# A change to a kernel

A Trainium2 kernel in raw Bass. Each change is traced through the code before it is run; then its result is given, and at the end why.

## The inputs

From the reference program:

~~~python
kernel_name = 'mk_flamingo_gated_d2_seqx_r8_8a50b4'
~~~

The reference program's inputs, by name, type and shape:

~~~text
x: float32 [8, 128, 128]
ctx_1024: float32 [8, 128, 128]
mask_Bx1xSxS2_ik1: int32 [8, 1, 128, 128]
mask_BxS2_if1: int32 [8, 128]
g_xattn: float32 [2]
g_ffn: float32 [2]
L0_xattn_w_out: float32 [128, 128]
L0_xattn_b_out: float32 [128]
L0_ffn_gate_w1: float32 [128, 128]
L0_ffn_gate_b1: float32 [128]
L0_ffn_gate_w2: float32 [8, 128]
L0_ffn_gate_b2: float32 [8]
L0_ffn_W1: float32 [512, 128]
L0_ffn_b1: float32 [512]
L0_ffn_W2: float32 [128, 512]
L0_ffn_b2: float32 [128]
L0_ffn_TW1: float32 [8, 512, 128]
L0_ffn_Tb1: float32 [8, 512]
L0_ffn_TW2: float32 [8, 128, 512]
L0_ffn_Tb2: float32 [8, 128]
L1_xattn_Wq_w: float32 [128, 128]
L1_xattn_Wq_b: float32 [128]
L1_xattn_Wk_w: float32 [128, 128]
L1_xattn_Wk_b: float32 [128]
L1_xattn_Wv_w: float32 [128, 128]
L1_xattn_Wv_b: float32 [128]
L1_ffn_w_router: float32 [16, 128]
L1_ffn_gate_up_proj: float32 [16, 128, 512]
L1_ffn_down_proj: float32 [16, 256, 128]
L1_ffn_w_gate: float32 [256, 128]
L1_ffn_w_up: float32 [256, 128]
L1_ffn_w_down: float32 [128, 256]
~~~

## The kernel

This version passes the check below. Parts that the changes do not touch are left out, as marked.

~~~python
from contextlib import ExitStack
import concourse.bass as bass
from concourse import mybir
ALU = mybir.AluOpType
ACT = mybir.ActivationFunctionType
F32 = mybir.dt.float32
BF16 = mybir.dt.bfloat16
I32 = mybir.dt.int32
U32 = mybir.dt.uint32
X = mybir.AxisListType.X
P = 128
MASKED_L0 = -1.0e22
# ... lines 13 to 17 left out
def flamingo_gated_blocks(nc, a, out):
    B, S, D = a["x"].shape
    HEADS = 16
    HD = D // HEADS
    E0, F0, _ = a["L0_ffn_TW1"].shape
    FC = F0 // P
    RO = P // E0
    E1, _, F1X2 = a["L1_ffn_gate_up_proj"].shape
    F1 = F1X2 // 2
    C1 = F1 // P
    assert S == P and D == P and B == 8 and HD * HEADS == D
    SCALE = float(D) ** -0.5
    HG = 4
    HB = HD + 1
    VAL_STEP = P + HB
# ... lines 33 to 38 stand in the diff
    FILL_ROWS = 8
    FILLS = REGION * E1 // (P * FILL_ROWS) + 1
    TURNS = 3
# ... lines 42 to 44 left out
    with ctx:
# ... lines 46 to 51 left out
        bank = score_banks + [pair_T[:, 0:512], pair_T[:, 512:1024]] + [ps(f"bank{i}") for i in range(5, 8)]
        sorted_rows = nc.dram_tensor("sorted_rows", (E1 * REGION + P, ROW), F32, kind="Internal").ap()
# ... lines 54 to 59 left out
        mW2T = early[:, 0:32, :].rearrange("p (b c) (q r) -> p b c q r", b=B, r=RO)
        w_t = sb("w_t", [P, 19, P])
        WO, GW1, WK, WV, W1, W2, WQ, WG, WU, WD = 0, 1, 2, 3, 4, 8, 12, 13, 15, 17
        w_small = sb("w_small", [P, 2, P])
        gate2T = sb("gate2T", [P, E0])
        routerT = sb("routerT", [P, E1])
# ... lines 66 to 68 left out
        tgate = sb("tgate", [P, 4])
        b_g1 = sb("b_g1", [P, 1])
        b_q = sb("b_q", [P, 1])
# ... lines 72 to 75 left out
        tb2 = sb("tb2", [E0 + 1, D])
# ... lines 77 to 80 left out
        ident = sb("ident", [P, P])
        ident_b = sb("ident_b", [P, P], BF16)
        before = sb("before", [P, P], BF16)
        ones_b = sb("ones_b", [P, P], BF16)
# ... lines 85 to 88 left out
        eps = sb("eps", [P, 1])
        minus_half = sb("minus_half", [P, 1])
        empty_rows = sb("empty_rows", [P, FILL_ROWS, ROW])
        expert_no = sb("expert_no", [P, E1])
        expert_high = sb("expert_high", [P, E1])
# ... lines 94 to 100 left out
        pad_b = sb("pad_b", [P, B, P], BF16)
        cT = sb("cT", [P, B, P])
        kT = sb("kT", [P, B, P])
        vh = sb("vh", [P, B, D])
        xn = sb("xn", [P, B, D])
        xnT = sb("xnT", [P, B, P])
# ... lines 107 to 118 left out
        mv = sb("mv", [P, 4, B, 2])
        var_ln = sb("var_ln", [P, B])
        rstd = sb("rstd", [P, 4, B])
# ... lines 122 to 124 left out
        g_rows = sb("g_rows", [E0 + 1, B, P])
# ... lines 126 to 128 left out
        uT = tw1[:, :, :].rearrange("p (b c) t -> p b c t", b=B)
        q1T = [sb(f"q1T{i}", [P, P]) for i in range(2)]
        p1 = c
        p1T = [sb(f"p1T{i}", [P, P]) for i in range(2)]
        neg_max1 = sb("neg_max1", [P, B])
        den1 = sb("den1", [P, B])
        rden1 = sb("rden1", [P, B])
        logit_max = sb("logit_max", [P, B])
        score = sb("score", [P, B])
        tmp_be = sb("tmp_be", [P, B, E1])
        choice = sb("choice", [P, B])
        rank = sb("rank", [P, B])
        one_hot_b = sb("one_hot_b", [P, B, E1], BF16)
        slot_i = sb("slot_i", [P, B], I32)
        count = sb("count", [P, E1])
# ... lines 144 to 146 left out
        first = sb("first", [P, E1])
        first_rows = sb("first_rows", [P, E1])
        end = sb("end", [P, E1])
        begun = sb("begun", [P, EXTRAS, E1])
# ... lines 151 to 157 left out
        x_rows = sb("x_rows", [P, B, ROW])
# ... lines 159 to 168 left out
        LOADS = [(0, 2), (2, 5), (5, E1)]
        SHARED = [(0, 0, 2, 3), (1, 0, 4, 5), (0, 1, 6, 7), (1, 1, 0, 1)]
        SHARED_OUT = (2, 3, 4, 5, 6, 7, 0, 1)
        xs_in = [sb(f"xs_in{i}", [P, D]) for i in range(2)]
        token_x = sb("token_x", [P, 1], I32)
        names = """gates_loaded x_loaded0 x_loaded1 x_loaded2 c_loaded0 c_loaded1 c_loaded2 mask_loaded0 mask_loaded1 mask_turned0 mask_turned1 w_loaded small_loaded in_turn0 in_turn1 in_turn2
            vector_step scalar_step pool_step
            ident_made consts_bf16 consts_made eps_made empty_made heads_made spread_made tanh_made
            bq_scaled wout_scaled x_plus_bout vh_scaled pad_copied pad_made mask_made
            var_ready rstd_ready rstd1_ready xn_written rows_T rows_T_out_v rows_T_out_s
            pre_ready pre_out_v pre_out_s keys_made vals_made
# ... lines 180 to 186 stand in the diff
            tiles_loaded0 tiles_loaded1 tiles_loaded2 extras_loaded tile_copied w_copied tile_T tile_T_out tile_gate tile_up tile_silu tile_act
            tile_y y_ready scatter_begun all_scattered x_scattered y_scattered0 y_scattered1 y_scattered2 y_scattered3""".split()
        sem = {n: ctx.enter_context(nc.semaphore(n)) for n in names}
# ... lines 190 to 197 left out
        def vals_window(i, g, h):
            at = (g // 2) * 2 * VAL_STEP + (g % 2) * P + 32 * h
            return vals[i][:, at:at + 32]
# ... lines 201 to 213 left out
        PARTS = [(0, 1), (1, 4), (4, 8)]
        W_GROUPS = [(0, 2), (2, 4), (4, 8), (8, 12), (12, 16), (16, 19)]
        def group(what, j):
            return [g[1:3] for g in GROUPS].index((what, j))
        def pre_emptied(what, j):
            n = group(what, j)
            e = GROUPS[n][4]
            return sem["pre_out_" + e], sum(g[4] == e for g in GROUPS[:n + 1])
        def groups_at(s, engine=None):
            return [(n, *g[1:]) for n, g in enumerate(GROUPS) if g[0] == s and engine in (None, g[4])]
# ... lines 224 to 229 stand in the diff
        STEPS = END
        def wait_in_turn(engine, n):
            for turn in range(TURNS):
                engine.wait_ge(sem[f"in_turn{turn}"], 16 * ((n - turn + TURNS - 1) // TURNS))
        @block.sync
        def _(sp):
            def load(dst, src, s, **kw):
                sp.dma_start(dst, src, **kw).then_inc(sem[s], 16)
            def load_x(i):
                rows = slice(*PARTS[i])
                load(x[:, rows, :], a["x"][rows].rearrange("b s d -> s b d"), f"x_loaded{i}")
            def load_mask(h):
                rows = slice(4 * h, 4 * h + 4)
# ... lines 243 to 271 left out
            begun = [0]
# ... lines 273 to 293 left out
            for i in range(len(LOADS)):
                lo, hi = LOADS[i]
# ... lines 296 to 311 left out
        def _(pool):
            steps = [0]
            def step(i):
                steps[0] += 1
                i.then_inc(sem["pool_step"], 1)
                pool.wait_ge(sem["pool_step"], steps[0])
# ... lines 318 to 349 left out
            def first_rstd(i):
                lo, hi = PARTS[i]
# ... lines 352 to 372 left out
            pool.tensor_scalar(b_q[:], b_q[:], SCALE, None, ALU.mult).then_inc(sem["bq_scaled"], 1)
# ... lines 374 to 378 left out
            pool.tensor_scalar(w_t[:, WO, :], w_t[:, WO, :], tgate[:, 0:1], None, ALU.mult).then_inc(sem["wout_scaled"], 1)
            pool.memset(g_rows[:], 1.0).then_inc(sem["consts_made"], 1)
            pool.memset(ones_b[:], 1.0).then_inc(sem["consts_bf16"], 1)
# ... lines 382 to 401 left out
            pool.tensor_scalar(pad_f[:], pad_i, 0.0, MASKED_L1, ALU.is_equal, ALU.mult).then_inc(sem["pad_copied"], 1)
# ... lines 403 to 409 left out
            pool.memset(empty_rows[:, :, 0:D], 0.0).then_inc(sem["empty_made"], 1)
            pool.memset(empty_rows[:, :, D + 1:ROW], 0.0).then_inc(sem["empty_made"], 1)
            pool.iota(empty_rows[:, :, D:D + 1].bitcast(I32), [[0, FILL_ROWS], [0, 1]], base=NO_TOKEN, channel_multiplier=0
                      ).then_inc(sem["empty_made"], 1)
            pool.iota(x_rows[:, :, D:D + 1].bitcast(I32), [[P, B], [0, 1]], base=0, channel_multiplier=1
# ... lines 415 to 421 left out
            pool.wait_ge(*pre_emptied("v", 1))
            pool.tensor_scalar(vh[:], vh[:], tgate[:, 1:2], None, ALU.mult).then_inc(sem["vh_scaled"], 1)
            pool.wait_ge(sem["g_made"], 1)
# ... lines 425 to 433 stand in the diff
                ).then_inc(sem["rows_sorted"], 16)
            def scatter_rows(rows, token, ready, done):
                pool.wait_ge(sem["y_ready"], ready)
                pool.sem_inc(sem["scatter_begun"], 1)
                pool.indirect_dma_start(
                    out=out.rearrange("b s d -> (b s) d"), in_=rows, in_offset=None, bounds_check=B * S - 1,
                    oob_is_err=False, compute_op=ALU.add,
# ... lines 441 to 443 left out
            for t in range(FIXED):
                scatter_rows(y_out[t % 4], sorted_in[:, t, D:D + 1], t + 1, y_scattered[t % 4])
# ... lines 446 to 450 left out
        def _(act):
            A = nc.scalar.activation
            steps = [0]
            def step(i):
                steps[0] += 1
                i.then_inc(sem["scalar_step"], 1)
                act.wait_ge(sem["scalar_step"], steps[0])
            def inv_std(n, rows, done):
                step(A(var_ln[:, rows], mv[:, n, rows, 1], ACT.Ln, bias=eps[:, 0:1]))
                A(rstd[:, n, rows], var_ln[:, rows], ACT.Exp, scale=-0.5).then_inc(sem[done], 1)
            for i, (lo, hi) in enumerate(PARTS):
                act.dma_start(c[:, lo:hi, :], a["ctx_1024"][lo:hi].rearrange("b s d -> s b d")).then_inc(sem[f"c_loaded{i}"], 16)
# ... lines 463 to 465 left out
            def empty_groups(s):
                for n, what, j, at, e in groups_at(s, "s"):
# ... lines 468 to 471 left out
                    elif what == "cT":
                        lo, hi = PARTS[j]
# ... lines 474 to 476 left out
                    else:
                        lo, hi = W_GROUPS[j]
# ... lines 479 to 492 left out
            for p in range(STEPS):
                b = chain_row(p, OUT_AT)
                if b is not None:
                    act.wait_ge(sem["o_T"], b + 1)
                    A(oT[:], bank[6][:, 2 * P:3 * P], ACT.Copy).then_inc(sem["o_T_out"], 1)
                b = chain_row(p, GATE_AT)
                if b is not None:
                    act.wait_ge(sem["xn2_T"], b + 1)
                    A(xnT[:, b, :], bank[7][:, 0:P], ACT.Copy).then_inc(sem["xn2_T_out"], 1)
# ... lines 502 to 510 left out
                if b is not None:
# ... lines 512 to 514 left out
                    A(o_headsT[:], in_bank(5, 2), ACT.Copy).then_inc(sem["heads_T_out"], 1)
                if p < PAIRS:
                    exps(2 * p + 1)
                if p == 0:
                    act.wait_ge(sem["gates_loaded"], 32)
                    A(tgate[:], gates[:], ACT.Tanh).then_inc(sem["tanh_made"], 1)
                empty_groups(p)
            act.wait_ge(sem["gate_out"], 1)
            A(gT[:], bank[2][0:E0, 0:B], ACT.Identity, scale=1.0 / S, bias=b_g2[:, 0:1]).then_inc(sem["g_made"], 1)
            nc.scalar.preload_act_table_set("gelu_apprx_tanh_and_others")
            act.wait_ge(sem["mb1_made"], 1)
            for b in range(B):
                act.wait_ge(sem["hidden"], b + 1)
                for f in range(FC):
                    i = A(uT[:, b, f, :], bank[b % 2][:, f * P:(f + 1) * P], ACT.Gelu_apprx_tanh, bias=mb1[:, f, b:b + 1])
# ... lines 530 to 580 stand in the diff
            for i in range(4):
                shared_silu(i)
            def tile_T_out(t):
                act.wait_ge(sem["tile_T"], t + 1)
                A(xs_T[t % 2], bank[t % 2][:, 0:P], ACT.Copy).then_inc(sem["tile_T_out"], 1)
            def w_copy(e):
                A(w_tile.rearrange("p c f -> p (c f)"), e, ACT.Copy).then_inc(sem["w_copied"], 1)
            def tile_silu(t):
                act.wait_ge(sem["tile_gate"], t + 1)
                A(silu_g[t % 2], bank[2 + t % 2][:, 0:F1], ACT.Silu).then_inc(sem["tile_silu"], 1)
# ... lines 591 to 604 left out
            with act.Fori(1, loops + 1) as i:
                _, e = nc.values_load_multi_w_load_instructions(
# ... lines 607 to 609 left out
                A(silu_g[1], bank[3][:, 0:F1], ACT.Silu).then_inc(sem["tile_silu"], 1)
# ... lines 611 to 613 left out
                A(xs_T[1], bank[1][:, 0:P], ACT.Copy).then_inc(sem["tile_T_out"], 1)
        @block.vector
        def _(v):
            steps = [0]
            def step(i):
                steps[0] += 1
                i.then_inc(sem["vector_step"], 1)
                v.wait_ge(sem["vector_step"], steps[0])
            def row_stats(n, b):
                step(v.bn_stats(stats[:, b, :], x[:, b, :]))
                return v.bn_aggr(mv[:, n, b, :], stats[:, b, :])
            def normed(n, b, done):
                v.tensor_scalar(xn[:, b, :], x[:, b, :], mv[:, n, b, 0:1], rstd[:, n, b:b + 1],
                                ALU.subtract, ALU.mult).then_inc(sem[done], 1)
# ... lines 628 to 632 left out
                            ).then_inc(sem["vector_step"], 1)
# ... lines 634 to 636 left out
            v.wait_ge(sem["vector_step"], steps[0])
# ... lines 638 to 653 left out
            def empty_groups(s):
                for n, what, j, at, e in groups_at(s, "v"):
                    v.wait_ge(sem["pre_ready"], n + 1)
                    rows = slice(4 * j, 4 * j + 4)
                    if what == "xn":
                        lo, hi = PARTS[j]
# ... lines 660 to 670 left out
                    else:
                        lo, hi = W_GROUPS[j]
# ... lines 673 to 683 left out
            for p in range(STEPS):
# ... lines 685 to 691 left out
                if b is not None:
# ... lines 693 to 697 left out
                    for k in range(2):
                        half = slice(2 * HG * k, 2 * HG * k + 2 * HG)
# ... lines 700 to 705 left out
                if b is not None:
                    v.wait_ge(sem["projected"], b + 1)
                    v.wait_ge(sem["x_plus_bout"], 1)
                    v.tensor_tensor(x[:, b, :], bank[7][:, P:2 * P], x[:, b, :], ALU.add).then_inc(sem["x1_made"], 1)
                    v.wait_ge(sem["x1_made"], b + 1)
                    row_stats(1, b).then_inc(sem["var_ready"], 1)
# ... lines 712 to 730 left out
            v.tensor_tensor(g_mix[:], g_col[:, :].unsqueeze(2).to_broadcast([P, B, RO]),
                            same_row[:, :].unsqueeze(1).to_broadcast([P, B, RO]), ALU.mult).then_inc(sem["g_mixed"], 1)
            v.wait_ge(sem["g_spread"], 2)
            v.tensor_tensor(mb1[:], bank[7][:, 0:FC * B].rearrange("p (c b) -> p c b", b=B),
                            b_1[:, :].unsqueeze(2).to_broadcast([P, FC, B]), ALU.add).then_inc(sem["mb1_made"], 1)
            w1_rows = w_t[:, W1:W1 + FC, :].rearrange("p c (q r) -> p (c q) r", r=RO)
            for m in range(16):
                v.wait_ge(sem["mixed"], m + 1)
                src = bank[3 + m % 4][:, :].rearrange("p (j b r) -> p j b r", b=B, r=RO)
                if m < 8:
                    to = mW1T[:, :, 4 * m:4 * m + 4, :]
                    base = w1_rows[:, 4 * m:4 * m + 4, :]
                else:
                    f, h = divmod(m - 8, 2)
                    to = mW2T[:, :, f, 4 * h:4 * h + 4, :]
# ... lines 746 to 823 stand in the diff
                v.wait_ge(sem["shared_silu"], i + 1)
                v.tensor_tensor(sharedT[:, f, 4 * h:4 * h + 4, :].rearrange("p b t -> p (b t)"),
                                bank[up_bank][:], silu_sh[i], ALU.mult).then_inc(sem["shared_act"], 1)
            def add_shared(b):
                v.wait_ge(sem["shared_out"], b + 1)
                v.scalar_tensor_tensor(out=x[:, b, :], in0=bank[SHARED_OUT[b]][:, 0:P],
                                       scalar=tgate[:, 3:4], in1=x[:, b, :], op0=ALU.mult, op1=ALU.add
# ... lines 831 to 840 left out
            def tile_act(t):
                v.wait_ge(sem["tile_silu"], t + 1)
                v.wait_ge(sem["tile_up"], t + 1)
                v.tensor_tensor(act_T[t % 2].rearrange("p c t -> p (c t)"), bank[4 + t % 2][:, 0:F1], silu_g[t % 2],
                                ALU.mult).then_inc(sem["tile_act"], 1)
# ... lines 846 to 908 left out
                              ).then_inc(sem["vector_step"], 1)
# ... lines 910 to 917 left out
        def _(pe):
            mm = pe.matmul
            def transpose(to, rows):
                n = rows.shape[0]
                return pe.transpose(to, rows, ident[0:n, 0:n])
            def col(i, n=1):
                return slice(i * P, (i + n) * P)
# ... lines 925 to 928 left out
            def run_groups(s):
                for n, what, j, at, e in groups_at(s):
# ... lines 931 to 939 left out
                    to = bank[at]
# ... lines 941 to 948 left out
                    elif what == "w":
                        pe.wait_ge(sem["w_loaded"], 12 * 16)
                        lo, hi = W_GROUPS[j]
# ... lines 952 to 968 left out
            def scores(p):
# ... lines 970 to 976 left out
                for u in (2 * p, 2 * p + 1):
# ... lines 978 to 983 left out
                    for j in range(4):
                        to = slice(32 * j, 32 * j + 32)
                        at = slice(32 * ((j + turn) % 4), 32 * ((j + turn) % 4) + 32)
# ... lines 987 to 1016 left out
            for p in range(STEPS):
# ... lines 1018 to 1043 left out
                if b is not None:
                    pe.wait_ge(sem["o_T_out"], b + 1)
                    pe.wait_ge(sem["wout_scaled"], 1)
                    if b == 0:
                        pe.wait_ge(*pre_emptied("xn", 2))
                    else:
                        pe.wait_ge(sem["gate_summed"], b)
                    mm(bank[7][:, col(1)], oT[:], w_t[:, WO, :], start=True, stop=True).then_inc(sem["projected"], 1)
                b = chain_row(p, GATE_AT)
                if b is not None:
                    pe.wait_ge(sem["xn2_T_out"], b + 1)
                    mm(bank[7][:, col(1)], w_t[:, GW1, :], xnT[:, b, :], start=True, stop=True).then_inc(sem["gate_hidden"], 1)
# ... lines 1056 to 1060 left out
            mm(bank[2][0:E0, 0:B], gate2T[:], h_sum[:], start=True, stop=True).then_inc(sem["gate_out"], 1)
            pe.wait_ge(sem["g_made"], 1)
            mm(bank[2][:, 16:16 + B], spread[:], gT[:], start=True, stop=True).then_inc(sem["g_spread"], 1)
# ... lines 1064 to 1081 left out
            for b in range(B):
                if b >= 2:
                    pe.wait_ge(sem["gelu_made"], b - 1)
                for f in range(FC):
                    n = mm(bank[b % 2][:, col(f)], mW1T[:, b, :, :].rearrange("p q r -> p (q r)")[:, col(f)],
                           xnT[:, b, :], start=True, stop=True)
                n.then_inc(sem["hidden"], 1)
                if b < B - 2:
                    mix(10 + b)
            pe.wait_ge(sem["mixed_out"], 16)
            pe.wait_ge(sem["pad_made"], 1)
# ... lines 1093 to 1185 stand in the diff
                for b in range(4 * h, 4 * h + 4):
                    for f in range(C1):
                        n = mm(bank[SHARED_OUT[b]][:, 0:P], sharedT[:, f, b, :], w_t[:, WD + f, :],
                               start=(f == 0), stop=(f == C1 - 1))
                    n.then_inc(sem["shared_out"], 1)
# ... lines 1191 to 1198 stand in the diff
                pe.wait_ge(sem["tile_copied"], t + 1)
                transpose(bank[t % 2][:, 0:P], xs_in[t % 2][:]).then_inc(sem["tile_T"], 1)
            def tile_hidden(t):
                pe.wait_ge(sem["tile_T_out"], t + 1)
                for at, half, done in ((2, 0, "tile_gate"), (4, F1, "tile_up")):
                    for f in range(C1):
                        n = mm(bank[at + t % 2][:, col(f)], gate_up[:, t, half + f * P:half + f * P + P], xs_T[t % 2],
# ... lines 1206 to 1227 left out
            with pe.Fori(1, loops + 1) as i:
                _, e = nc.values_load_multi_w_load_instructions(
# ... lines 1230 to 1265 left out
~~~

## The check

Each version is built for the chip and then run in the instruction-level simulator with its race detector on. The run must end, and the outputs must be finite and agree with the reference within bounds. A version can fail by a data race, a semaphore race, a deadlock, NaN or inf, wrong values, a read of memory that it has not written, or a refusal by the build. The simulator fills memory that was never written with NaN and refuses most reads of bytes that still belong to an earlier tile. The race detector takes semaphore waits and drains, with what follows from them, as order. Queue order serves between TensorE's matmuls and transposes, except in the row-tile case below; on another engine it does not order a compute instruction's write after an earlier compute instruction's read, whatever the distance. It also counts as data races, when nothing orders them, two engines on one PSUM bank and 32-partition quadrant, reads included; two matmuls from different row tiles of one tiling mode into one bank and quadrant; and two Pool instructions in which different Q7 cores both read or both write the same 16 partitions, the cores being counted from each operand's start partition. A wait on an engine's compute instruction covers its earlier compute instructions. Most reads of SBUF or PSUM bytes last written under another tensor's name are refused, padding included.

## Change 1, to the kernel above

~~~diff
--- before.py
+++ after.py
@@ -33,6 +33,7 @@
     UB = HEADS // HG
     UNITS = UB * B
     REGION = B * S
+    XN3_POOL, RSTD4_POOL = 8, 0
     FIXED = E1 - 1
     EXTRAS = B * S // P
     ROW = D + 2
@@ -180,7 +181,7 @@
             scores max_made probs_made probs_T probs_T_out heads_out heads_T_out heads_back o_normed o_T o_T_out
             projected x1_made xn2_made xn2_T xn2_T_out gate_hidden gate_summed
             gate_out g_made g_spread g_mixed mb1_made g_rows_made mixed mixed_out hidden gelu_made ffn_out x2_made
-            var3_ready rstd3_ready xn3_made xn3_T xn3_T_out q_ready q_out scores1 max1_made probs1 rden1_made probs1_T probs1_T_out
+            var3_ready rstd3_ready xn3_made xn3_pool rstd4_pool xn3_T xn3_T_out q_ready q_out scores1 max1_made probs1 rden1_made probs1_T probs1_T_out
             attn1 x3_made var4_ready rstd4_ready xn4_made xn4_T xn4_T_out
             logits logit_max_made exp_made one_hot_made ranks routed counted loops_made rows_sorted
             shared_hidden shared_silu shared_act shared_out acc_made acc_out
@@ -224,6 +225,17 @@
         def chain_row(p, offset):
             b, r = divmod(p - offset, 2)
             return b if r == 0 and 0 <= b < B else None
+        def row_at(s, skew):
+            return range(s - skew, s - skew + 1) if 0 <= s - skew < B else range(0)
+        GROUP = [(0, 4), (4, 6), (6, 8)]
+        ROUTE = (0, 1, 0)
+        def in_group(q, col):
+            lo, hi = GROUP[q]
+            return bank[ROUTE[q]][:, col:col + (hi - lo) * E1].rearrange("p (b e) -> p b e", e=E1)
+        def rstd4_made(b):
+            return (sem["rstd4_pool"], b + 1) if b < RSTD4_POOL else (sem["rstd4_ready"], b + 1 - RSTD4_POOL)
+        def xn3_made(b):
+            return (sem["xn3_pool"], b + 1) if b < XN3_POOL else (sem["xn3_made"], b + 1 - XN3_POOL)
         HEADS_AT, BACK_AT, OUT_AT, GATE_AT = 3, 4, 5, 6
         def score_bank(u):
             return 6 if u == 3 else u % 3 if u < 3 else (u - 1) % 3
@@ -425,9 +437,27 @@
             pool.wait_ge(sem["consts_made"], 3)
             pool.tensor_copy(g_rows[0:E0, :, :], gT[:, :].unsqueeze(2).to_broadcast([E0, B, P])
                              ).then_inc(sem["g_rows_made"], 1)
+            def second_norm(b):
+                pool.wait_ge(sem["var3_ready"], b + 1)
+                step(pool.tensor_tensor(var_ln[:, b:b + 1], mv[:, 2, b, 1:2], eps[:], ALU.add))
+                step(pool.tensor_tensor(rstd[:, 2, b:b + 1], var_ln[:, b:b + 1], minus_half[:], ALU.pow))
+                pool.tensor_scalar(xn[:, b, :], x[:, b, :], mv[:, 2, b, 0:1], rstd[:, 2, b:b + 1],
+                                   ALU.subtract, ALU.mult).then_inc(sem["xn3_pool"], 1)
+            def third_rstd(b):
+                pool.wait_ge(sem["var4_ready"], b + 1)
+                step(pool.tensor_tensor(var_ln[:, b:b + 1], mv[:, 3, b, 1:2], eps[:], ALU.add))
+                pool.tensor_tensor(rstd[:, 3, b:b + 1], var_ln[:, b:b + 1], minus_half[:], ALU.pow
+                                   ).then_inc(sem["rstd4_pool"], 1)
+            for s in range(B + 4):
+                for b in row_at(s, 0):
+                    if b < XN3_POOL:
+                        second_norm(b)
+                for b in row_at(s, 4):
+                    if b < RSTD4_POOL:
+                        third_rstd(b)
             wait_in_turn(pool, EXPERTS_IN + FILLS)
             for b in range(B):
-                pool.wait_ge(sem["routed"], b // 2 + 1)
+                pool.wait_ge(sem["routed"], 1 if b < 4 else b // 2)
                 pool.indirect_dma_start(
                     out=sorted_rows, in_=x_rows[:, b, :], in_offset=None,
                     out_offset=bass.IndirectOffsetOnAxis(ap=slot_i[:, b:b + 1].bitcast(U32), axis=0)
@@ -530,51 +560,59 @@
                 i.then_inc(sem["gelu_made"], 1)
             nc.scalar.preload_act_table_set(LN_EXP_SET)
             def score_exp(q):
-                pair = slice(2 * q, 2 * q + 2)
+                group = slice(*GROUP[q])
                 act.wait_ge(sem["logit_max_made"], q + 1)
-                A(score[:, pair], logit_max[:, pair], ACT.Exp, scale=-1.0).then_inc(sem["exp_made"], 1)
-            act.wait_ge(sem["bq_scaled"], 1)
-            for s in range(B + 6):
-                if 3 <= s < B + 3:
-                    b = s - 3
-                    act.wait_ge(sem["max1_made"], b + 1)
-                    A(p1[:, b, :], bank[4 + b % 2][:, 0:P], ACT.Exp, bias=neg_max1[:, b:b + 1],
-                      accum_out=den1[:, b:b + 1]).then_inc(sem["probs1"], 1)
-                if 2 <= s < B + 2:
-                    b = s - 2
-                    act.wait_ge(sem["q_ready"], b + 1)
-                    if b >= 2:
-                        act.wait_ge(sem["scores1"], b - 1)
-                    A(q1T[b % 2][:], bank[2 + b % 2][:, P:2 * P], ACT.Identity, scale=SCALE, bias=b_q[:, 0:1]
-                      ).then_inc(sem["q_out"], 1)
-                if 5 <= s < B + 5:
-                    b = s - 5
+                A(score[:, group], logit_max[:, group], ACT.Exp, scale=-1.0).then_inc(sem["exp_made"], 1)
+            def exp_p1(b):
+                act.wait_ge(sem["max1_made"], b + 1)
+                A(p1[:, b, :], bank[4 + b % 2][:, 0:P], ACT.Exp, bias=neg_max1[:, b:b + 1],
+                  accum_out=den1[:, b:b + 1]).then_inc(sem["probs1"], 1)
+            def q_bias(b):
+                act.wait_ge(sem["q_ready"], b + 1)
+                if b >= 2:
+                    act.wait_ge(sem["scores1"], b - 1)
+                A(q1T[b % 2][:], bank[2 + b % 2][:, P:2 * P], ACT.Identity, scale=SCALE, bias=b_q[:, 0:1]
+                  ).then_inc(sem["q_out"], 1)
+            def rstd3(b):
+                if b >= XN3_POOL:
+                    act.wait_ge(sem["var3_ready"], b + 1)
+                    inv_std(2, slice(b, b + 1), "rstd3_ready")
+            def rstd4(b):
+                if b >= RSTD4_POOL:
                     act.wait_ge(sem["var4_ready"], b + 1)
                     inv_std(3, slice(b, b + 1), "rstd4_ready")
-                if 3 <= s < B + 3:
-                    b = s - 3
-                    act.wait_ge(sem["probs1_T"], b + 1)
-                    if b >= 2:
-                        act.wait_ge(sem["attn1"], b - 1)
-                    A(p1T[b % 2][:], bank[6][:, 0:P], ACT.Copy).then_inc(sem["probs1_T_out"], 1)
-                if s == B + 5:
-                    score_exp(2)
-                if 1 <= s < B + 1:
-                    b = s - 1
-                    act.wait_ge(sem["xn3_T"], b + 1)
-                    A(xnT[:, b, :], bank[2 + b % 2][:, 0:P], ACT.Copy).then_inc(sem["xn3_T_out"], 1)
-                if s < B:
-                    act.wait_ge(sem["var3_ready"], s + 1)
-                    inv_std(2, slice(s, s + 1), "rstd3_ready")
-                if 6 <= s:
-                    b = s - 6
-                    act.wait_ge(sem["xn4_T"], b + 1)
-                    A(xnT[:, b, :], bank[7][:, 0:P], ACT.Copy).then_inc(sem["xn4_T_out"], 1)
-                if s == B + 1:
+            def p1_T_out(b):
+                act.wait_ge(sem["probs1_T"], b + 1)
+                if b >= 2:
+                    act.wait_ge(sem["attn1"], b - 1)
+                A(p1T[b % 2][:], bank[6][:, 0:P], ACT.Copy).then_inc(sem["probs1_T_out"], 1)
+            def xn3_T_out(b):
+                act.wait_ge(sem["xn3_T"], b + 1)
+                A(xnT[:, b, :], bank[2 + b % 2][:, 0:P], ACT.Copy).then_inc(sem["xn3_T_out"], 1)
+            def xn4_T_out(b):
+                act.wait_ge(sem["xn4_T"], b + 1)
+                A(xnT[:, b, :], bank[7][:, 0:P], ACT.Copy).then_inc(sem["xn4_T_out"], 1)
+            act.wait_ge(sem["bq_scaled"], 1)
+            for s in range(14):
+                for b in row_at(s, 3):
+                    exp_p1(b)
+                for b in row_at(s, 2):
+                    q_bias(b)
+                for b in row_at(s, 5):
+                    rstd4(b)
+                for b in row_at(s, 3):
+                    p1_T_out(b)
+                for b in row_at(s, 1):
+                    xn3_T_out(b)
+                for b in row_at(s, 0):
+                    rstd3(b)
+                for b in row_at(s, 6):
+                    xn4_T_out(b)
+                if s == 11:
                     score_exp(0)
-                if s == B + 3:
+                if s == 13:
                     score_exp(1)
-            score_exp(3)
+            score_exp(2)
             def shared_silu(i):
                 act.wait_ge(sem["shared_hidden"], 2 * i + 1)
                 A(silu_sh[i], bank[SHARED[i][2]][:], ACT.Silu).then_inc(sem["shared_silu"], 1)
@@ -746,78 +784,96 @@
                     base = w_t[:, W2 + f, :].rearrange("p (q r) -> p q r", r=RO)[:, 4 * h:4 * h + 4, :]
                 v.tensor_tensor(to.rearrange("p b j r -> p j b r"), src, base.unsqueeze(2).to_broadcast([P, 4, B, RO]),
                                 ALU.add).then_inc(sem["mixed_out"], 1)
-            def in_route(q, at):
-                return bank[q % 2][:, at:at + 2 * E1].rearrange("p (b e) -> p b e", e=E1)
-            def per_pair(const):
-                return const[:, :].unsqueeze(1).to_broadcast([P, 2, E1])
+            def per_batch(const, q):
+                lo, hi = GROUP[q]
+                return const[:, :].unsqueeze(1).to_broadcast([P, hi - lo, E1])
             def route_choice(q):
-                pair = slice(2 * q, 2 * q + 2)
+                lo, hi = GROUP[q]
+                group = slice(lo, hi)
                 v.wait_ge(sem["logits"], q + 1)
                 v.wait_ge(sem["consts_made"], 11)
-                v.tensor_reduce(logit_max[:, pair], in_route(q, 0), X, ALU.max).then_inc(sem["logit_max_made"], 1)
+                v.tensor_reduce(logit_max[:, group], in_group(q, 0), X, ALU.max).then_inc(sem["logit_max_made"], 1)
                 v.wait_ge(sem["logit_max_made"], q + 1)
-                step(v.tensor_tensor(tmp_be[:, pair, :], in_route(q, 0),
-                                     logit_max[:, pair].unsqueeze(2).to_broadcast([P, 2, E1]), ALU.is_equal))
-                step(v.scalar_tensor_tensor(out=tmp_be[:, pair, :], in0=tmp_be[:, pair, :], scalar=-float(E1),
-                                            in1=per_pair(expert_high), op0=ALU.mult, op1=ALU.add))
-                step(v.tensor_reduce(choice[:, pair], tmp_be[:, pair, :], X, ALU.min))
-                v.tensor_tensor(one_hot_b[:, pair, :], per_pair(expert_no),
-                                choice[:, pair].unsqueeze(2).to_broadcast([P, 2, E1]), ALU.is_equal
+                step(v.tensor_tensor(tmp_be[:, group, :], in_group(q, 0),
+                                     logit_max[:, group].unsqueeze(2).to_broadcast([P, hi - lo, E1]), ALU.is_equal))
+                step(v.scalar_tensor_tensor(out=tmp_be[:, group, :], in0=tmp_be[:, group, :], scalar=-float(E1),
+                                            in1=per_batch(expert_high, q), op0=ALU.mult, op1=ALU.add))
+                step(v.tensor_reduce(choice[:, group], tmp_be[:, group, :], X, ALU.min))
+                v.tensor_tensor(one_hot_b[:, group, :], per_batch(expert_no, q),
+                                choice[:, group].unsqueeze(2).to_broadcast([P, hi - lo, E1]), ALU.is_equal
                                 ).then_inc(sem["one_hot_made"], 1)
+            def route_score(q):
+                group = slice(*GROUP[q])
+                v.wait_ge(sem["exp_made"], q + 1)
+                step(v.tensor_scalar(score[:, group], score[:, group], 1.0, None, ALU.add))
+                v.reciprocal(x_rows[:, group, D + 1], score[:, group]).then_inc(sem["vector_step"], 1)
+                steps[0] += 1
             def route_slots(q):
-                pair = slice(2 * q, 2 * q + 2)
-                v.wait_ge(sem["exp_made"], q + 1)
-                step(v.tensor_scalar(score[:, pair], score[:, pair], 1.0, None, ALU.add))
-                v.reciprocal(x_rows[:, pair, D + 1], score[:, pair]).then_inc(sem["vector_step"], 1)
-                steps[0] += 1
+                group = slice(*GROUP[q])
                 v.wait_ge(sem["ranks"], q + 1)
-                step(v.tensor_tensor(tmp_be[:, pair, :], in_route(q, 64), one_hot_b[:, pair, :], ALU.mult))
-                step(v.tensor_reduce(rank[:, pair], tmp_be[:, pair, :], X, ALU.add))
-                v.scalar_tensor_tensor(out=slot_i[:, pair], in0=choice[:, pair], scalar=float(REGION), in1=rank[:, pair],
+                step(v.tensor_tensor(tmp_be[:, group, :], in_group(q, 64), one_hot_b[:, group, :], ALU.mult))
+                step(v.tensor_reduce(rank[:, group], tmp_be[:, group, :], X, ALU.add))
+                v.scalar_tensor_tensor(out=slot_i[:, group], in0=choice[:, group], scalar=float(REGION), in1=rank[:, group],
                                        op0=ALU.mult, op1=ALU.add).then_inc(sem["routed"], 1)
-            for s in range(B + 6):
-                if s < B:
-                    v.wait_ge(sem["ffn_out"], s + 1)
-                    v.scalar_tensor_tensor(out=x[:, s, :], in0=bank[s % 2][:, 0:P], scalar=tgate[:, 2:3],
-                                           in1=x[:, s, :], op0=ALU.mult, op1=ALU.add).then_inc(sem["x2_made"], 1)
-                if 3 <= s < B + 3:
-                    b = s - 3
-                    v.wait_ge(sem["scores1"], b + 1)
-                    v.tensor_reduce(neg_max1[:, b:b + 1], bank[4 + b % 2][:, 0:P], X, ALU.max, negate=True
-                                    ).then_inc(sem["max1_made"], 1)
-                if 6 <= s:
-                    b = s - 6
-                    v.wait_ge(sem["rstd4_ready"], b + 1)
-                    v.tensor_scalar(x_rows[:, b, 0:D], x[:, b, :], mv[:, 3, b, 0:1], rstd[:, 3, b:b + 1],
-                                    ALU.subtract, ALU.mult).then_inc(sem["xn4_made"], 1)
-                if 4 <= s < B + 4:
-                    b = s - 4
-                    v.wait_ge(sem["rden1_made"], b + 1)
-                    v.wait_ge(sem["attn1"], b + 1)
-                    v.scalar_tensor_tensor(out=x[:, b, :], in0=bank[6][:, P:2 * P], scalar=rden1[:, b:b + 1],
-                                           in1=x[:, b, :], op0=ALU.mult, op1=ALU.add).then_inc(sem["x3_made"], 1)
-                if 1 <= s < B + 1:
-                    b = s - 1
-                    v.wait_ge(sem["rstd3_ready"], b + 1)
+            def x2(b):
+                v.wait_ge(sem["ffn_out"], b + 1)
+                v.scalar_tensor_tensor(out=x[:, b, :], in0=bank[b % 2][:, 0:P], scalar=tgate[:, 2:3],
+                                       in1=x[:, b, :], op0=ALU.mult, op1=ALU.add).then_inc(sem["x2_made"], 1)
+            def stats3(b):
+                v.wait_ge(sem["x2_made"], b + 1)
+                row_stats(2, b).then_inc(sem["var3_ready"], 1)
+            def xn3(b):
+                if b >= XN3_POOL:
+                    v.wait_ge(sem["rstd3_ready"], b + 1 - XN3_POOL)
                     normed(2, b, "xn3_made")
-                if s < B:
-                    v.wait_ge(sem["x2_made"], s + 1)
-                    row_stats(2, s).then_inc(sem["var3_ready"], 1)
-                if 3 <= s < B + 3:
-                    b = s - 3
-                    v.wait_ge(sem["probs1"], b + 1)
-                    v.reciprocal(rden1[:, b:b + 1], den1[:, b:b + 1]).then_inc(sem["rden1_made"], 1)
-                if 4 <= s < B + 4:
-                    b = s - 4
-                    v.wait_ge(sem["x3_made"], b + 1)
-                    row_stats(3, b).then_inc(sem["var4_ready"], 1)
-                if s in (B + 2, B + 4, B + 5):
-                    route_slots((s - B - 1) // 2)
-                if s in (B, B + 2, B + 4):
-                    route_choice((s - B) // 2)
-            route_choice(3)
-            route_slots(3)
-            v.tensor_copy(count[:], bank[1][:, 128:128 + E1]).then_inc(sem["counted"], 1)
+            def max1(b):
+                v.wait_ge(sem["scores1"], b + 1)
+                v.tensor_reduce(neg_max1[:, b:b + 1], bank[4 + b % 2][:, 0:P], X, ALU.max, negate=True
+                                ).then_inc(sem["max1_made"], 1)
+            def rden_made(b):
+                v.wait_ge(sem["probs1"], b + 1)
+                v.reciprocal(rden1[:, b:b + 1], den1[:, b:b + 1]).then_inc(sem["rden1_made"], 1)
+            def x3(b):
+                v.wait_ge(sem["rden1_made"], b + 1)
+                v.wait_ge(sem["attn1"], b + 1)
+                v.scalar_tensor_tensor(out=x[:, b, :], in0=bank[6][:, P:2 * P], scalar=rden1[:, b:b + 1],
+                                       in1=x[:, b, :], op0=ALU.mult, op1=ALU.add).then_inc(sem["x3_made"], 1)
+            def stats4(b):
+                v.wait_ge(sem["x3_made"], b + 1)
+                row_stats(3, b).then_inc(sem["var4_ready"], 1)
+            def xn4(b):
+                v.wait_ge(*rstd4_made(b))
+                v.tensor_scalar(x_rows[:, b, 0:D], x[:, b, :], mv[:, 3, b, 0:1], rstd[:, 3, b:b + 1],
+                                ALU.subtract, ALU.mult).then_inc(sem["xn4_made"], 1)
+            for s in range(14):
+                for b in row_at(s, 0):
+                    x2(b)
+                for b in row_at(s, 3):
+                    max1(b)
+                for b in row_at(s, 6):
+                    xn4(b)
+                for b in row_at(s, 4):
+                    x3(b)
+                for b in row_at(s, 1):
+                    xn3(b)
+                for b in row_at(s, 0):
+                    stats3(b)
+                for b in row_at(s, 3):
+                    rden_made(b)
+                for b in row_at(s, 4):
+                    stats4(b)
+                if s == 10:
+                    route_choice(0)
+                if s == 12:
+                    route_slots(0)
+                if s == 13:
+                    route_choice(1)
+                if s == 14:
+                    route_slots(1)
+            route_choice(2)
+            route_score(2)
+            route_slots(2)
+            v.tensor_copy(count[:], bank[ROUTE[2]][:, 128:128 + E1]).then_inc(sem["counted"], 1)
             def shared_act(i):
                 f, h, gate_bank, up_bank = SHARED[i]
                 v.wait_ge(sem["shared_hidden"], 2 * i + 2)
@@ -1093,93 +1149,116 @@
             pe.wait_ge(sem["vh_scaled"], 1)
             pe.wait_ge(sem["g_rows_made"], 1)
             def ranks(q):
+                lo, hi = GROUP[q]
+                n = hi - lo
                 pe.wait_ge(sem["one_hot_made"], q + 1)
                 pe.wait_ge(sem["consts_bf16"], 3)
-                pair = bank[q % 2][:, 64:64 + 2 * E1]
-                mm(pair, before[:], one_hot_b[:, 2 * q:2 * q + 2, :], start=True, stop=False, skip_group_check=True)
-                for b in range(2 * q):
-                    mm(pair, ones_b[:], one_hot_b[:, b:b + 1, :].to_broadcast([P, 2, E1]), start=False, stop=False,
-                       skip_group_check=True)
-                n = mm(bank[q % 2][:, 64 + E1:64 + 2 * E1], ones_b[:], one_hot_b[:, 2 * q, :], start=False, stop=True,
-                       skip_group_check=True)
-                if q == B // 2 - 1:
+                mm(bank[ROUTE[q]][:, 64:64 + n * E1], before[:], one_hot_b[:, lo:hi, :], start=True, stop=False,
+                   skip_group_check=True)
+                for b in range(hi - 1):
+                    first = max(b + 1 - lo, 0)
+                    i = mm(bank[ROUTE[q]][:, 64 + first * E1:64 + n * E1], ones_b[:],
+                           one_hot_b[:, b:b + 1, :].to_broadcast([P, n - first, E1]), start=False, stop=(b == hi - 2),
+                           skip_group_check=True)
+                if q == len(GROUP) - 1:
                     for b in range(B):
-                        n = mm(bank[q % 2][:, 128:128 + E1], ones_b[:], one_hot_b[:, b, :], start=(b == 0), stop=(b == B - 1),
+                        i = mm(bank[ROUTE[q]][:, 128:128 + E1], ones_b[:], one_hot_b[:, b, :], start=(b == 0), stop=(b == B - 1),
                                skip_group_check=True)
-                n.then_inc(sem["ranks"], 1)
-            def shared_part(w, h, at):
-                mm(bank[at][:], w_t[:, w, :], xnT[:, 4 * h:4 * h + 4, :], start=True, stop=True
+                i.then_inc(sem["ranks"], 1)
+            def shared_half(w, h, to, half):
+                return mm(bank[to][:, col(2 * half, 2)], w_t[:, w, :], xnT[:, 4 * h + 2 * half:4 * h + 2 * half + 2, :],
+                          start=True, stop=True)
+            FIRST_HALF = [(w, to, half) for w, to in ((WG, 2), (WU, 3), (WG + 1, 4), (WU + 1, 5)) for half in range(2)]
+            begun = [0]
+            def shared_first(n):
+                for w, to, half in FIRST_HALF[begun[0]:begun[0] + n]:
+                    if half == 0:
+                        pe.wait_ge(*((sem["q_out"], B) if to < 4 else (sem["probs1"], B)))
+                        pe.wait_ge(sem["xn4_T_out"], 4)
+                    i = shared_half(w, 0, to, half)
+                    if half == 1:
+                        i.then_inc(sem["shared_hidden"], 1)
+                begun[0] += n
+            def shared_part(w, h, to):
+                mm(bank[to][:], w_t[:, w, :], xnT[:, 4 * h:4 * h + 4, :], start=True, stop=True
                    ).then_inc(sem["shared_hidden"], 1)
-            for s in range(B + 8):
-                if s < B:
-                    pe.wait_ge(sem["gelu_made"], B - 1 + s if s < 2 else s + 1)
-                    if s >= 2:
-                        pe.wait_ge(sem["x2_made"], s - 1)
-                    o = bank[s % 2][:, 0:P]
-                    for f in range(FC):
-                        mm(o, uT[:, s, f, :], mW2T[:, s, f, :, :].rearrange("p q r -> p (q r)"), start=(f == 0), stop=False)
-                    mm(o, g_rows[:, s, :], tb2[:], start=False, stop=True).then_inc(sem["ffn_out"], 1)
-                if 8 <= s:
-                    b = s - 8
-                    pe.wait_ge(sem["xn4_T_out"], b + 1)
-                    if b % 2 == 1 and b > 1:
-                        ranks((b - 3) // 2)
-                    if b in (0, 2):
-                        pe.wait_ge(sem["x2_made"], B - 1 + b // 2)
-                    elif b in (4, 6):
-                        pe.wait_ge(sem["routed"], b // 2 - 1)
-                    n = mm(bank[b // 2 % 2][:, b % 2 * E1:(b % 2 + 1) * E1], xnT[:, b, :], routerT[:], start=True, stop=True)
-                    if b % 2 == 1:
-                        n.then_inc(sem["logits"], 1)
-                if 4 <= s < B + 4:
-                    b = s - 4
-                    pe.wait_ge(sem["probs1"], b + 1)
-                    if b >= 1:
-                        pe.wait_ge(sem["x3_made"], b)
-                    transpose(bank[6][:, 0:P], p1[:, b, :]).then_inc(sem["probs1_T"], 1)
-                if 2 <= s < B + 2:
-                    b = s - 2
-                    pe.wait_ge(sem["xn3_made"], b + 1)
-                    if b >= 2:
-                        pe.wait_ge(sem["q_out"], b - 1)
-                    transpose(bank[2 + b % 2][:, 0:P], xn[:, b, :]).then_inc(sem["xn3_T"], 1)
-                if 3 <= s < B + 3:
-                    b = s - 3
-                    pe.wait_ge(sem["q_out"], b + 1)
-                    if b >= 2:
-                        pe.wait_ge(sem["probs1"], b - 1)
-                    o = bank[4 + b % 2][:, 0:P]
-                    mm(o, q1T[b % 2][:], kT[:, b, :], start=True, stop=False)
-                    mm(o, ident_b[:], pad_b[:, b, :], start=False, stop=True).then_inc(sem["scores1"], 1)
-                if 7 <= s < B + 7:
-                    b = s - 7
-                    pe.wait_ge(sem["xn4_made"], b + 1)
-                    transpose(bank[7][:, 0:P], x_rows[:, b, 0:D]).then_inc(sem["xn4_T"], 1)
-                if 4 <= s < B + 4:
-                    b = s - 4
-                    pe.wait_ge(sem["probs1_T_out"], b + 1)
-                    mm(bank[6][:, col(1)], p1T[b % 2][:], vh[:, b, :], start=True, stop=True).then_inc(sem["attn1"], 1)
-                if 2 <= s < B + 2:
-                    b = s - 2
-                    pe.wait_ge(sem["xn3_T_out"], b + 1)
-                    mm(bank[2 + b % 2][:, col(1)], w_t[:, WQ, :], xnT[:, b, :], start=True, stop=True
-                       ).then_inc(sem["q_ready"], 1)
-                if s == B + 4:
-                    pe.wait_ge(sem["q_out"], B)
-                    shared_part(WG, 0, 2)
-                if s == B + 5:
-                    shared_part(WU, 0, 3)
-                if s == B + 6:
-                    pe.wait_ge(sem["probs1"], B)
-                    shared_part(WG + 1, 0, 4)
-            shared_part(WU + 1, 0, 5)
+            def ffn(b):
+                pe.wait_ge(sem["gelu_made"], B - 1 + b if b < 2 else b + 1)
+                if b >= 2:
+                    pe.wait_ge(sem["x2_made"], b - 1)
+                o = bank[b % 2][:, 0:P]
+                for f in range(FC):
+                    mm(o, uT[:, b, f, :], mW2T[:, b, f, :, :].rearrange("p q r -> p (q r)"), start=(f == 0), stop=False)
+                mm(o, g_rows[:, b, :], tb2[:], start=False, stop=True).then_inc(sem["ffn_out"], 1)
+            def xn3_T(b):
+                pe.wait_ge(*xn3_made(b))
+                if b >= 2:
+                    pe.wait_ge(sem["q_out"], b - 1)
+                transpose(bank[2 + b % 2][:, 0:P], xn[:, b, :]).then_inc(sem["xn3_T"], 1)
+            def q_of(b):
+                pe.wait_ge(sem["xn3_T_out"], b + 1)
+                mm(bank[2 + b % 2][:, col(1)], w_t[:, WQ, :], xnT[:, b, :], start=True, stop=True
+                   ).then_inc(sem["q_ready"], 1)
+            def scores1(b):
+                pe.wait_ge(sem["q_out"], b + 1)
+                if b >= 2:
+                    pe.wait_ge(sem["probs1"], b - 1)
+                o = bank[4 + b % 2][:, 0:P]
+                mm(o, q1T[b % 2][:], kT[:, b, :], start=True, stop=False)
+                mm(o, ident_b[:], pad_b[:, b, :], start=False, stop=True).then_inc(sem["scores1"], 1)
+            def p1_T(b):
+                pe.wait_ge(sem["probs1"], b + 1)
+                if b >= 1:
+                    pe.wait_ge(sem["x3_made"], b)
+                transpose(bank[6][:, 0:P], p1[:, b, :]).then_inc(sem["probs1_T"], 1)
+            def attn(b):
+                pe.wait_ge(sem["probs1_T_out"], b + 1)
+                mm(bank[6][:, col(1)], p1T[b % 2][:], vh[:, b, :], start=True, stop=True).then_inc(sem["attn1"], 1)
+            def xn4_T(b):
+                pe.wait_ge(sem["xn4_made"], b + 1)
+                if b >= 1:
+                    pe.wait_ge(sem["xn4_T_out"], b)
+                transpose(bank[7][:, 0:P], x_rows[:, b, 0:D]).then_inc(sem["xn4_T"], 1)
+            def logits(b):
+                pe.wait_ge(sem["xn4_T_out"], b + 1)
+                q = 0 if b < 4 else b // 2 - 1
+                lo, hi = GROUP[q]
+                if b == lo:
+                    pe.wait_ge(*((sem["x2_made"], B - 1), (sem["x2_made"], B), (sem["routed"], 1))[q])
+                i = mm(bank[ROUTE[q]][:, (b - lo) * E1:(b - lo + 1) * E1], xnT[:, b, :], routerT[:], start=True, stop=True)
+                if b == hi - 1:
+                    i.then_inc(sem["logits"], 1)
+            for s in range(16):
+                for b in row_at(s, 0):
+                    ffn(b)
+                for b in row_at(s, 8):
+                    logits(b)
+                for b in row_at(s, 4):
+                    p1_T(b)
+                for b in row_at(s, 2):
+                    xn3_T(b)
+                for b in row_at(s, 3):
+                    scores1(b)
+                for b in row_at(s, 7):
+                    xn4_T(b)
+                for b in row_at(s, 4):
+                    attn(b)
+                for b in row_at(s, 2):
+                    q_of(b)
+                if s == 11:
+                    ranks(0)
+                if s == 14:
+                    ranks(1)
+                if s in (13, 14, 15):
+                    shared_first(2)
+            shared_first(2)
+            ranks(2)
             pe.wait_ge(sem["x3_made"], B)
             shared_part(WG, 1, 6)
-            ranks(3)
             shared_part(WU, 1, 7)
             pe.wait_ge(sem["routed"], 3)
+            pe.wait_ge(sem["counted"], 1)
             shared_part(WG + 1, 1, 0)
-            pe.wait_ge(sem["counted"], 1)
             shared_part(WU + 1, 1, 1)
             def shared_down(h):
                 pe.wait_ge(sem["shared_act"], 2 * h + 2)
@@ -1191,8 +1270,8 @@
             shared_down(0)
             shared_down(1)
             pe.wait_ge(sem["acc_made"], 4)
-            for _ in range(4):
-                mm(bank[3][:], ident[:], w_t[:, WG:WG + 4, :], start=True, stop=True)
+            for _ in range(1):
+                mm(bank[3][:, 0:2 * P], ident[:], w_t[:, WG:WG + 2, :], start=True, stop=True)
             wait_in_turn(pe, EXPERTS_IN)
             pe.wait_ge(sem["acc_made"], B)
             def tile_transpose(t):
~~~

### Trace

1. Hunks in order.
- Constants: `XN3_POOL, RSTD4_POOL = 8, 0`.
- Semaphores: adds `xn3_pool`, `rstd4_pool`.
- Helpers: `row_at`, `GROUP = [(0, 4), (4, 6), (6, 8)]`, `ROUTE = (0, 1, 0)`, `in_group`, `rstd4_made`, `xn3_made`.
- Pool: `second_norm` (writes `var_ln`, `rstd`, `xn`), `third_rstd`, and a new wait value on `routed` before the row scatter.
- Scalar: the loop becomes functions over `range(14)`; `score_exp` goes by group.
- Vector: same reshaping over `range(14)`; the score arithmetic leaves `route_slots` for a new `route_score`; banks 0 and 1 hold logits, ranks and counts.
- TensorE: `ranks` and `logits` by group, `shared_first` in halves on banks 2 to 5, loop `range(16)`, moved `routed` and `counted` waits.
- TensorE tail: one filler matmul of 256 columns instead of four of 512.

2. Third norm on Pool. With `XN3_POOL` 8, `second_norm(b)` runs for b = 0..7 after `var3_ready` b+1. Each dependent op is closed by `step`, which waits on `pool_step`. `xn3_made(b)` gives TensorE `(xn3_pool, b+1)`, and 8 increments arrive. `rstd3` and `xn3` do nothing, so `rstd3_ready` and the old `xn3_made` have no users here. Operands are SBUF only, as Pool requires.

Is `var_ln[:, b]` raced by Scalar's `inv_std(3, ...)`? Scalar waits `var4_ready` b+1, which follows `x3_made`, `attn1`, `q_ready`, `xn3_T` and finally `xn3_pool`. That chain orders it after Pool's read. The same chain orders Pool's read of `x` before Vector's `x3` write.

3. Fourth rstd. `RSTD4_POOL` is 0, so `third_rstd` never runs and `rstd4_made(b)` is `(rstd4_ready, b+1)`. Scalar supplies 8. Counts agree.

4. Does the pipeline reach routing? TensorE at s = 10: `logits(2)`, `p1_T(6)`, `scores1(7)`, `xn4_T(3)`, `attn(6)`. Vector at s = 10 runs `max1(7)`, `xn4(4)`, `x3(6)`, `rden_made(7)`, `stats4(6)`, then `route_choice(0)`, which waits `logits` 1. That comes from `logits(3)` at TensorE s = 11, needing `xn4_T_out` 4, which Scalar gives at s = 9 after `xn4_T(3)`. No cycle. TensorE `ranks(0)` at s = 11 then gets `one_hot_made` 1, and Scalar's `score_exp(0)` at s = 11 gets `logit_max_made` 1.

5. Vector at s = 12: `route_slots(0)` waits `ranks` 1 and raises `routed` to 1. At s = 13: `xn4(7)`, then `route_choice(1)` on `logits` 2, raised by `logits(5)` at TensorE s = 13. Then the loop has `if s == 14: route_slots(1)`. The loop is `for s in range(14)`, so s ends at 13. Is `route_slots(1)` called elsewhere? After the loop stand only `route_choice(2)`, `route_score(2)`, `route_slots(2)`. So group 1 never gets slots: `slot_i[:, 4:6]` is not written by any printed line.

6. Scores. The old `route_slots(q)` did the `exp_made` wait, the add of 1.0 and `v.reciprocal(x_rows[:, pair, D + 1], ...)` for all q. These lines now live in `route_score`, whose only call is `route_score(2)`. So `x_rows[:, 0:6, D + 1]` loses its writer. Other printed writers of `x_rows` are the `iota` into `D:D + 1` and `xn4` into `0:D`; neither covers column D + 1. Lines 415 to 421 are left out, and whether something there fills that column cannot be seen.

7. What happens after s = 13. TensorE s = 14: `logits(6)` waits `routed` 1, satisfied; `xn4_T(7)` has `xn4_made` 8; `ranks(1)` has `one_hot_made` 2 and sets `ranks` to 2. s = 15: `logits(7)` sets `logits` to 3. Vector passes `route_choice(2)`; Scalar's `score_exp(2)` sets `exp_made` to 3; `ranks(2)` sets `ranks` to 3; `route_slots(2)` sets `routed` to 2, its final value, and `counted` follows.

8. Pool's scatter. `pool.wait_ge(sem["routed"], 1 if b < 4 else b // 2)` is 1 for b = 0..3, 2 for b = 4, 5, and 3 for b = 6, 7. At `routed` 1 Pool issues `in_=x_rows[:, 0, :]`, all D + 2 columns, including the unwritten D + 1 of step 6. At `routed` 2, supplied by group 2, it issues b = 4 with `ap=slot_i[:, 4:5].bitcast(U32)`, indices never written. Taken as a row number, the fill pattern lies almost surely outside `sorted_rows`.

9. Waits for 3. Pool for b = 6 and TensorE at `pe.wait_ge(sem["routed"], 3)` both need a third increment, and only q = 0 and q = 2 give one. That is a certain deadlock if the run survives step 8. It shows only when all progress has stopped, while Pool's reads come earlier: `routed` 1 and 2 are reached before TensorE's wait can be the last thing standing.

10. Remaining places. Bank 0 reuse by group 2: `logits(6)` waits `routed` 1, after Vector's last group 0 read. Bank 1: `x2_made` 8 precedes `logits(4)`. `ranks` for q = 0: `start=True` over 4 × E1 columns, then b = 0..2 onto columns from `first` = b+1; it accumulates on set bits, and `start` clears bits of the bank but not data, as the Trainium skill's PSUM page states, so the logits stay readable. `shared_first`: 3 × 2 + 2 = 8 halves, four increments of `shared_hidden` in the old bank order, guarded by `q_out` 8 or `probs1` 8. These close.

11. Weighing. Three omissions follow from printed lines: scores of batches 0 to 5, slots of batches 4 and 5, and the third `routed`. The first met in time is Pool's DMA reading the unwritten score column, then the unwritten indices, with the hang last. If the simulator lets a NaN payload pass through a DMA, the b = 4 index should still stop it. The forecast is a refused read of unwritten memory or out-of-bounds access, with deadlock the nearest alternative.

Verdict before the run: it reads memory that it has not written, or goes out of bounds (chance of passing: 2 in 100).

### Result

The version read memory that it had not written, or went out of bounds.

~~~text
RuntimeError: Attempt to read data for sbuf tensor x_rows (id: 107) accessed memory that's partially uninitialized
~~~

## Trying a fix

Step 6 found it: the partially uninitialized `x_rows` in the message fits column `D + 1` of batches 0 to 5, since only `route_score(2)` is called. Steps 5, 8 and 9 show the companion slip: `route_slots(1)` is unreachable. Each group needs both calls, the score before `routed`.

~~~diff
--- before.py
+++ after.py
@@ -866,9 +866,10 @@
                     route_choice(0)
                 if s == 12:
+                    route_score(0)
                     route_slots(0)
                 if s == 13:
                     route_choice(1)
-                if s == 14:
-                    route_slots(1)
+            route_score(1)
+            route_slots(1)
             route_choice(2)
             route_score(2)
~~~

All score columns and slots are now written before the `routed` increment that admits their scatter, and `routed` reaches 3. The new `exp_made` waits could deadlock, but Scalar reaches `score_exp(0)` and `score_exp(1)` through `xn4_T(5)` and `xn4_T(7)`, which need only earlier Vector work. Groups 0 and 1 finish before `route_choice(2)`. The residual risk is a race or count in a left-out line. Chance of passing: 88 in 100.

The patched version passed the check.

The run confirms that both calls per group, in these places, let the check pass; it was not run on a chip. The patch cures the fault: the scores of batches 0 to 5 and the slots of batches 4 and 5 are computed again, and `routed` gets its third increment. It gives up no part of the change, since `s == 14` never occurred. The added `route_score(0)` and the calls for group 1 moved behind the loop were run only together, so neither part is proven alone.

## Why change 1 failed

The rule comes from the check: most reads of bytes that nothing has written are refused, and this DMA's read of `x_rows` was one. Before the change, `route_slots(q)` itself held the add of 1.0 and the `v.reciprocal` into column D + 1, ahead of its `routed` increment, and it was called for all four pairs. So no wait on `routed` could let a scatter through before its scores were written.

A chip would be harmed too, by the code alone (not run): stale scores for six batches, stale indices for batches 4 and 5, and waits for `routed` 3 when only two increments exist.

The trace in hindsight. Step 6 decided it, with step 8 placing the read: `route_score(2)` is the only call, and the scatter takes the whole row. The result settles the doubt over the left-out lines 415 to 421: they do not fully initialise `x_rows`. Steps 5 and 9 named further faults, the unreachable `if s == 14:` and the missing third `routed`. Both follow from the code, were hidden by the earlier stop, and are absent from the patched version. Step 8's "almost surely outside `sorted_rows`" was a guess about the index, and step 11's account of a NaN payload passing a DMA was not needed; neither was run.

To carry over. When a function is split or its calls are placed at fixed loop steps, count the calls of each part for every group and check each step number against the loop's range, then follow the missing writes and increments to their readers and waits.
